# A change to a kernel

A Trainium2 kernel in raw Bass. Each change is traced through the code before it is run; then its result is given, and at the end why.

## The inputs

The reference program's inputs, by name, type and shape:

~~~text
L0_attn_x: float32 [16, 512, 128]
L0_attn_W_in: float32 [128, 512]
L0_attn_W_xp: float32 [256, 129]
L0_attn_W_B: float32 [64, 256]
L0_attn_W_C: float32 [64, 256]
L0_attn_W_out: float32 [256, 128]
L0_attn_D: float32 [256]
L0_attn_A_log: float32 []
L0_ffn_Wg: float32 [8, 128]
L0_ffn_ln_scale: float32 [8, 128]
L0_ffn_ln_bias: float32 [8, 128]
L0_ffn_W1: float32 [8, 128, 32]
L0_ffn_b1: float32 [8, 32]
L0_ffn_W2: float32 [8, 32, 128]
L0_ffn_b2: float32 [8, 128]
L1_attn_Wq: float32 [1024, 128]
L1_attn_Wk: float32 [1024, 128]
L1_attn_Wv: float32 [128, 128]
L1_attn_Wdl: float32 [192, 128]
L1_attn_Wdt: float32 [16, 128]
L1_attn_Wout: float32 [128, 128]
L1_attn_A_log: float32 [16]
L1_attn_dt_bias: float32 [16]
L1_attn_Lp: float32 [16, 12]
L1_attn_ln_g: float32 [128]
L1_attn_ln_b: float32 [128]
L1_ffn_wf: float32 [128, 128]
L1_ffn_uf: float32 [128, 128]
L1_ffn_bf: float32 [128]
L1_ffn_wi: float32 [128, 128]
L1_ffn_ui: float32 [128, 128]
L1_ffn_bi: float32 [128]
L1_ffn_wc: float32 [128, 128]
L1_ffn_uc: float32 [128, 128]
L1_ffn_bc: float32 [128]
L1_ffn_wo: float32 [128, 128]
L1_ffn_uo: float32 [128, 128]
L1_ffn_bo: float32 [128]
L1_ffn_in_c: float32 [128]
~~~

## The kernel

This version passes the check below. Parts that the changes do not touch are left out, as marked.

~~~python
import numpy as np
B, T, D = 16, 512, 128
TILES = T // 128
INNER, STATE = 256, 64
E, HID = 8, 32
H, HS, HD = 16, 64, 8
LEVELS = 10
CHUNK = 32
NODES = 32
EPS = 1e-5
BIG = 1e30
def _weight_columns():
# ... lines 13 to 30 left out
        at += width
    return out, at
def build(nc, x, weights, consts, out):
    import concourse.bass as bass
    from concourse import mybir
    from contextlib import ExitStack
    fp32, bf16, fp32r = mybir.dt.float32, mybir.dt.bfloat16, mybir.dt.float32r
    ACT, ALU, AX = mybir.ActivationFunctionType, mybir.AluOpType, mybir.AxisListType
    wat, wwidth = _offsets(_weight_columns())
    cat, cwidth = _offsets(_const_columns())
    with ExitStack() as ctx:
        def sb(name, cols, dt=fp32, rows=128):
            return ctx.enter_context(nc.sbuf_tensor(name, [rows, cols], dt))
        def psum(name):
            return ctx.enter_context(nc.psum_tensor(name, [128, 512], fp32))
        def sem(name):
            return ctx.enter_context(nc.semaphore(name))
        kept = wat["WinT"][0]
        W = sb("W", kept)
        K = sb("K", cwidth)
        def w(name, a=0, b=None, rows=128):
            at, width = wat[name]
            t = W if at < kept else gx
            at -= 0 if at < kept else kept
            return t[0:rows, at + a:at + (width if b is None else b)]
        def k(name, a=0, b=None, rows=128):
            at, width = cat[name]
            return K[0:rows, at + a:at + (width if b is None else b)]
        def tile(t, n, width=128):
            return t[:, n * width:(n + 1) * width]
        ident = k("ident")
        MBC = sb("MBC", 2 * INNER)
        MB, MC = MBC[:, 0:INNER], MBC[:, INNER:2 * INNER]
        Mdelta = sb("Mdelta", 128)
        Gh = sb("Gh", H * 128, fp32r)
        Gl = sb("Gl", H * 128, fp32r)
        GT = sb("GT", H * 128)
        gates_xh = sb("gates_xh", 3 * D, fp32r)
        gates_xl = sb("gates_xl", 3 * D, fp32r)
        bias_u = sb("bias_u", 2)
        neg_a0 = sb("neg_a0", 1)
        neg_a1 = sb("neg_a1", H)
        expert_b = sb("expert_b", 4 * E * HID, bf16)
        b2_b = sb("b2_b", 4 * D, bf16)
        rank = sb("rank", E)
        ones = sb("ones", 1)
        upto = sb("upto", 128)
        xin = sb("xin", T)
        st0 = sb("st0", TILES * 6)
        mv0 = sb("mv0", TILES * 2)
        sm0 = sb("sm0", 8 * TILES)
        xn = sb("xn", T)
        xh = sb("xh", T)
        xnT = sb("xnT", T)
        xhT = sb("xhT", T)
        sp0 = sb("sp0", T)
        decay0 = sb("decay0", T)
        xi = sb("xi", 2 * T)
        y = sb("y", 2 * T)
        th = sb("th", 2 * T)
        gelu = sb("gelu", 2 * T)
        lgT = sb("lgT", 128)
        oh = sb("oh", 128)
        ohT = lgT
        lv = sb("lv", 4 * 128 + 64)
        mask_b = sb("mask_b", 128, bf16)
        oh_b = sb("oh_b", 128, bf16)
        x1 = sb("x1", T)
        st1 = sb("st1", TILES * 6)
        mv1 = sb("mv1", TILES * 2)
        sm1 = sb("sm1", 2 * TILES)
        st2 = sb("st2", TILES * 6)
        mv2 = sb("mv2", TILES * 2)
        sm2 = sb("sm2", 2 * TILES)
        skip = sb("skip", T)
        xn1 = sb("xn1", T)
        x1T = sb("x1T", T)
        x1P = sb("x1P", T)
        VDW = 432
        vdw = sb("vdw", TILES * VDW)
        lam = sb("lam", TILES * 160)
        x1Th = sb("x1Th", T, fp32r)
        x1Tl = sb("x1Tl", T, fp32r)
        cgt = sb("cgt", 64)
        lev = sb("lev", 256)
        e4 = sb("e4", 320)
        neg_ident = sb("neg_ident", 128)
        hide = sb("hide", 1)
        alpha = sb("alpha", 256)
        gx = sb("gx", H * T)
        pair = sb("pair", TILES * 512)
        nodesT = sb("nodesT", TILES * 512)
        lam_own = sb("lam_own", 64 * 6)
        member = sb("member", NODES)
        left_t = sb("left_t", 128)
        rbit = sb("rbit", 5)
        ones_to = sb("ones_to", 6)
        own_coef = sb("own_coef", 6)
        vp = sb("vp", 2048)
        vbd = sb("vbd", TILES * 512)
        rs = sb("rs", 2048)
        ms = sb("ms", 2048)
        nodes = ms
        yt, ytT, ob = rs[:, 0:T], rs[:, T:2 * T], skip
        tf, ti, tg = ms[:, 0:T], ms[:, T:2 * T], rs[:, 3 * T:4 * T]
        ym = sb("ym", 2 * 512)
        dts = pair[:, 0:10 * 64]
        lvs = sb("lvs", 128)
        cell = sb("cell", T)
        hx_dram = nc.dram_tensor("hx_scratch", (B, 128, T), fp32, kind="Internal").ap()
        res_dram = nc.dram_tensor("res_scratch", (B, 128, T), fp32, kind="Internal").ap()
        res = sb("res", T)
        WQ, WK = w("Wq"), w("Wk")
        POOL_ADDS = 9
        spare = sb("spare", 2 * T)
        free = [tile(t, n, T) for t in (y, gelu, xi, th) for n in range(2)] \
            + [t[:, :] for t in (xnT, xhT, xn, xh, xin, decay0, MBC)] \
            + [w("Win"), W[:, wat["Wout0"][0]:wat["b2"][0]], tile(spare, 0, T), tile(spare, 1, T)]
        end_hx = free[0:9] + [tile(vp, n, T) for n in range(4)] \
            + [cell[:, :], W[:, wat["gates_c"][0]:wat["gates_c"][0] + T], free[18]]
        end_res = free[9:18] + [tile(GT, n, T) for n in range(4)] + [lam[:, 0:T], res[:, :], x1[:, :]]
        c_out = sp0
        P0 = [psum(f"p0_{n}") for n in range(3)]
        P1 = [psum(f"p1_{n}") for n in range(5)]
        names = """ident_loaded front_loaded products_loaded consts_loaded heads_loaded loaded folded setup_ps setup_ev bias_ready G_ps G_ready Gh_ready Gl_ready gates_xh_ready gates_xl_ready
            x_loaded st0_ready mv0_ready ln0_steps r0_ready vr_steps q0_ready rr_ready xn_ready xh_ready
            xnT_ps xhT_ps xnT_ready xhT_ready logit_ps top1_steps ohT_ready delta_ps sp0_steps delta_ready decay0_ready
            xi0_ps xi1_ps xi0_ready xi1_ready b0_ps b1_ps bx0_ready bx1_ready h0_ready h1_ready
            c0_ps c1_ps ch0_ready ch1_ready yd0_ready yd1_ready z0_ps z1_ps th0_ready th1_ready
            sz0_ready sz1_ready y0_ready y1_ready u0_ps u1_ps g0_ready g1_ready out0_ps x1_ready
            st1_ready mv1_ready ln1_ready r1_ready xn1_ready x1T_ps x1T_ready x1P_ready x1Th_ready x1Tl_ready vdw_ps vdw_ready hx_stored
            lam_steps lam_ready dt_in dt_act dt_steps g_ready cgT_ps cgt_ready cgc_ps
            lev_abs e4_ready alpha_steps vp_ready r_ps r_copied m_ps m_copied
            gx_ps gx_copied cgrow_ready diff_ready diff_abs decay_ready own_steps lamx_ready nodes_ready nodesT_ready
            s_ps lam_ps dlam_ready w_ready vbd_zero vbd_ready y1_ps ym_ready y2_ps lev_ps lev_ready levsum_ready
            yt_ready ytT_ps ytT_ready wo_ps ob_ready st2_ready mv2_ready ln2_ready r2_ready n_ready
            res_init skip_ready ng_ready res_ready res_stored f_ps i_ps g_ps tf_ready ti_ready tg_ready ig_ready c_ready
            cp_ps cp_ready end_loaded0 end_loaded1 end_loaded2 end_sum end_tanh end_add end_pool_add end_stored""".split()
        R = {n: sem(n) for n in names}
        def later(i, n=0):
            return not (isinstance(i, int) and i == 0 and n == 0)
        def view(ap, spec, **sizes):
            return ap.rearrange(spec, **sizes)
        def spread(ap, shape):
            return ap.broadcast_to(shape)
        def head_bank(h):
            return P1[(2 + h) % 5] if h < 4 else P1[(3, 4, 0)[(h - 4) % 3]]
        block = ctx.enter_context(nc.Block())
        def schedule(eng, first, stages, last):
            first()
            stages(0, 1)
            with eng.Fori(1, B - 1) as i:
                stages(i, i + 1)
            last()
        @block.sync
        def _(sp):
            def first():
                load_x(0)
                heads, rest, front = wat["Wq"][0], cat["sel6"][0], wat["Wvdw"][0]
                sp.dma_start(K[:, 0:rest], consts[:, 0:rest]).then_inc(R["ident_loaded"], 16)
                sp.dma_start(W[:, 0:front], weights[:, 0:front]).then_inc(R["front_loaded"], 16)
                sp.dma_start(gx[:, 0:heads - kept], weights[:, kept:heads]).then_inc(R["products_loaded"], 16)
                sp.dma_start(K[:, rest:cwidth], consts[:, rest:cwidth]).then_inc(R["consts_loaded"], 16)
                sp.dma_start(gx[:, heads - kept:wwidth - kept], weights[:, heads:wwidth]).then_inc(R["heads_loaded"], 16)
                sp.dma_start(W[:, front:kept], weights[:, front:kept]).then_inc(R["loaded"], 16)
            def load_x(j):
                if later(j):
                    sp.wait_ge(R["x1_ready"], j)
                src = x[j:j + 1] if isinstance(j, int) else x[bass.ds(j, 1)]
                sp.dma_start(view(xin[:, :], "p (a k d) -> p a k d", a=1, d=D),
                             view(src, "a (k p) d -> p a k d", p=128)).then_inc(R["x_loaded"], 16)
            def row(dram, b):
                return view(dram[b:b + 1] if isinstance(b, int) else dram[bass.ds(b, 1)], "a p n -> p (a n)")
            def store_hx(i):
                sp.wait_ge(R["vdw_ready"], 4 * i + 4)
                sp.dma_start(view(row(hx_dram, i), "p (k d) -> p k d", d=D),
                             view(vdw[:, :], "p (k c) -> p k c", k=TILES)[:, :, 144:272]).then_inc(R["hx_stored"], 16)
            def store_res(i):
                sp.wait_ge(R["res_ready"], i + 1)
                sp.dma_start(row(res_dram, i), res[:, :]).then_inc(R["res_stored"], 16)
            def load(group, hx, rs):
                for b in range(*hx):
                    sp.dma_start(end_hx[b], row(hx_dram, b)).then_inc(R[f"end_loaded{group}"], 16)
                for b in range(*rs):
                    sp.dma_start(end_res[b], row(res_dram, b)).then_inc(R[f"end_loaded{group}"], 16)
            def stages(i, j):
                if j is not None:
                    load_x(j)
                if later(i):
                    store_res(i - 1)
                store_hx(i)
            def store(b, end_view, src):
                sp.dma_start(view(out[b], "(k p) d -> p k d", p=128)[:, end_view], view(src, "p (k d) -> p k d", d=D)[:, end_view])\
                    .then_inc(R["end_stored"], 16)
            def last():
                sp.wait_ge(R["res_stored"], 16 * (B - 2))
                sp.wait_ge(R["hx_stored"], 16 * (B - 1))
                sp.wait_ge(R["x1_ready"], B)
                sp.wait_ge(R["u1_ps"], B)
                load(0, (0, 9), (0, 9))
                sp.wait_ge(R["cp_ps"], 1)
                load(1, (13, 15), (0, 0))
                sp.wait_ge(R["r_ps"], 4 * B)
                load(1, (9, 13), (0, 0))
                sp.wait_ge(R["nodes_ready"], B)
                sp.wait_ge(R["alpha_steps"], B)
                load(2, (0, 0), (13, 14))
                sp.wait_ge(R["m_ps"], 4 * B)
                load(2, (0, 0), (9, 13))
                whole = slice(0, TILES)
                for b in range(POOL_ADDS):
                    sp.wait_ge(R["end_pool_add"], b + 1)
                    store(b, whole, end_hx[b])
                for b in range(POOL_ADDS, B - 1):
                    sp.wait_ge(R["end_add"], b + 1 - POOL_ADDS)
                    store(b, whole, end_hx[b])
                for half in range(2):
                    sp.wait_ge(R["end_add"], B - POOL_ADDS + 1 + half)
                    store(B - 1, slice(2 * half, 2 * half + 2), end_hx[B - 1])
                sp.wait_ge(R["end_stored"], 16 * (B + 1))
            schedule(sp, first, stages, last)
        @block.tensor
        def _(pe):
            def delta_weights():
                pe.wait_ge(R["front_loaded"], 16)
                pe.wait_ge(R["products_loaded"], 16)
                for q in range(2):
                    mm = pe.matmul(P1[1][:, 0:128], w("WinT", 128 * q, 128 * q + 128),
                                   spread(w("wdelta", q, q + 1), [128, 128]), start=(q == 0), stop=(q == 1))
                mm.then_inc(R["setup_ps"], 1)
            def expert_bias():
                for e in range(E):
                    mm = pe.matmul(P1[0][32 * (e % 4):32 * (e % 4) + 32, e // 4:e // 4 + 1],
                                   w("W1", HID * e, HID * e + HID), w("lnb", e, e + 1), start=True, stop=True)
                pe.wait_ge(R["consts_loaded"], 16)
                rows, at, width = k("ident", 0, 32, 32), cat["expert"][0], E * HID + 3
                for c in range(4):
                    to = slice(32 * c, 32 * c + 32)
                    pe.matmul(P1[0][to, 2:2 + width], rows, K[0:32, at:at + width], start=True, stop=True)
                    mm = pe.matmul(P1[0][to, 2 + width:2 + width + D], rows, w("b2", rows=32), start=True, stop=True)
                mm.then_inc(R["setup_ps"], 1)
            def inner_products():
# ... lines 273 to 351 left out
            def logits(j):
# ... lines 353 to 356 left out
                pe.wait_ge(R["xnT_ready"], j + 1)
                for c in range(4):
                    mm = pe.matmul(P0[2][32 * c:32 * c + 32, 0:128], w("WgT"), tile(xnT, c), start=True, stop=True)
                mm.then_inc(R["logit_ps"], 1)
            def deltas(j):
                pe.matmul(P0[0][:, :], Mdelta[:, :], xnT[:, :], start=True, stop=True).then_inc(R["delta_ps"], 1)
            def project(j, bank, free, value, lhs, done):
                pe.wait_ge(R[free], value)
                pe.matmul(P0[bank][:, :], lhs, xnT[:, :], start=True, stop=True).then_inc(R[done], 1)
# ... lines 366 to 413 left out
            def values(j):
                pe.wait_ge(R["x1T_ready"], j + 1)
                for n, free in enumerate(("dlam_ready", "ym_ready", "yt_ready", "x1Th_ready")):
                    if n == 0 and not later(j):
                        pe.wait_ge(R["G_ready"], 8)
                    if n == 3:
                        pe.wait_ge(R[free], j + 1)
                    elif later(j):
                        pe.wait_ge(R[free], 4 * j)
# ... lines 423 to 479 left out
            def node_matrices(i):
# ... lines 481 to 483 left out
                for g in range(4):
# ... lines 485 to 489 left out
                    for a in range(4):
                        h = 4 * g + a
                        mm = pe.matmul(bank[:, 120 * a:120 * a + 120], tile(GT, h),
# ... lines 493 to 566 left out
            def recurrence(i, j, n):
# ... lines 568 to 571 left out
                free, done = ("g0_ready", "g1_ready", "x1_ready")[n], ("f_ps", "i_ps", "g_ps")[n]
                pe.wait_ge(R[free], B if j is None else j + 1)
# ... lines 574 to 694 left out
        def _(act):
# ... lines 696 to 701 left out
            def scan_weights():
                for n, dst in enumerate((MB, MC)):
                    act.wait_ge(R["setup_ps"], 4 + n)
                    act.activation(dst[:, :], P1[2 - n][:, 0:256], ACT.Copy).then_inc(R["setup_ev"], 1)
            def fold_heads(order, m):
                act.wait_ge(R["G_ps"], order + 1)
                act.activation(tile((pair, GT)[m % 2], m // 2, 512), P1[(0, 1, 3, 4)[order % 4]][:, :], ACT.Copy,
                               scale=HS ** -0.5).then_inc(R["G_ready"], 1)
            def heads_high_part():
                act.wait_ge(R["G_ready"], 4)
                for half in range(2):
                    act.activation(tile(Gh, half, 1024), tile(pair, half, 1024), ACT.Copy).then_inc(R["Gh_ready"], 1)
            def first():
# ... lines 715 to 720 left out
                turned_n(0)
                act.wait_ge(R["setup_ps"], 1)
                act.activation(Mdelta[:, :], P1[1][:, 0:128], ACT.Copy).then_inc(R["setup_ev"], 1)
                turned_h(0)
                delta(0)
                act.wait_ge(R["setup_ps"], 3)
                for n in range(2):
                    cp = act.activation(tile(y, n, 512), P1[3 + n][:, :], ACT.Copy)
                cp.then_inc(R["setup_ev"], 1)
                xi_copy(0)
                act.wait_ge(R["setup_ev"], 2)
                decay(0)
                fold_heads(0, 0)
                scan_weights()
                gelus()
                fold_heads(1, 2)
                gate_tanh(0, 0)
                fold_heads(2, 4)
                gate_tanh(0, 1)
                fold_heads(3, 6)
                gate_gelu(0, 0)
                gate_gelu(0, 1)
                logs()
                act.wait_ge(R["heads_loaded"], 16)
                act.activation(gates_xh[:, :], w("gates_x"), ACT.Copy).then_inc(R["gates_xh_ready"], 1)
                heads_high_part()
                act.wait_ge(R["loaded"], 16)
                act.activation(neg_a1[:, :], w("A1"), ACT.Exp).then_inc(R["setup_ev"], 1)
                act.mul(w("uo"), w("uo"), 0.5)
                fold_heads(4, 1)
                fold_heads(5, 3)
                rstd(0, mv1[:, :], sm1, "mv1_ready", "ln1_ready", "r1_ready")
                fold_heads(6, 5)
                fold_heads(7, 7)
                turned1(0)
                chunk_order(0)
                high_part(0)
            def rstd0(j):
                act.wait_ge(R["mv0_ready"], j + 1)
                act.activation(sm0[:, 0:4], view(mv0[:, :], "p (k s) -> p k s", s=2)[:, :, 1], ACT.Ln, bias=EPS)\
                    .then_inc(R["ln0_steps"], 1)
                act.wait_ge(R["ln0_steps"], 2 * j + 1)
                act.activation(sm0[:, 4:8], sm0[:, 0:4], ACT.Exp, scale=-0.5).then_inc(R["r0_ready"], 1)
                act.wait_ge(R["vr_steps"], 2 * j + 2)
                act.activation(sm0[:, 16:20], sm0[:, 12:16], ACT.Ln, bias=EPS).then_inc(R["ln0_steps"], 1)
                act.wait_ge(R["ln0_steps"], 2 * j + 2)
                act.activation(sm0[:, 20:24], sm0[:, 16:20], ACT.Exp, scale=-0.5).then_inc(R["q0_ready"], 1)
            def turned_n(j):
                if later(j):
                    act.wait_ge(R["z1_ps"], j)
                act.wait_ge(R["xnT_ps"], j + 1)
                act.activation(xnT[:, :], P0[0][:, :], ACT.Copy).then_inc(R["xnT_ready"], 1)
            def turned_h(j):
                if later(j):
                    act.wait_ge(R["u1_ps"], j)
                act.wait_ge(R["xhT_ps"], j + 1)
                act.activation(xhT[:, :], P0[1][:, :], ACT.Copy).then_inc(R["xhT_ready"], 1)
            def delta(j):
                act.wait_ge(R["delta_ps"], j + 1)
                if later(j):
                    act.wait_ge(R["delta_ready"], j)
                act.activation(sp0[:, :], P0[0][:, :], ACT.Abs).then_inc(R["sp0_steps"], 1)
                act.wait_ge(R["sp0_steps"], 3 * j + 1)
                act.activation(sp0[:, :], sp0[:, :], ACT.Exp, scale=-1.0).then_inc(R["sp0_steps"], 1)
                act.wait_ge(R["sp0_steps"], 3 * j + 2)
                act.activation(sp0[:, :], sp0[:, :], ACT.Ln, bias=1.0).then_inc(R["sp0_steps"], 1)
            def decay(j):
                act.wait_ge(R["delta_ready"], j + 1)
                act.activation(decay0[:, :], decay0[:, :], ACT.Exp, scale=neg_a0[:, 0:1]).then_inc(R["decay0_ready"], 1)
            def xi_copy(j):
                if later(j):
                    act.wait_ge(R["yd1_ready"], j)
                for q, bank in ((0, 1), (1, 2)):
                    act.wait_ge(R[f"xi{q}_ps"], j + 1)
                    act.activation(tile(xi, q, T), P0[bank][:, :], ACT.Copy).then_inc(R[f"xi{q}_ready"], 1)
            def gate_tanh(j, q):
                if later(j):
                    act.wait_ge(R[f"y{q}_ready"], j)
                act.wait_ge(R[f"z{q}_ps"], j + 1)
                act.activation(tile(th, q, T), P0[1 + q][:, :], ACT.Tanh, scale=0.5).then_inc(R[f"th{q}_ready"], 1)
            def gate_gelu(j, q):
                if q == 0 and later(j):
                    act.wait_ge(R["out0_ps"], j)
                act.wait_ge(R[f"u{q}_ps"], j + 1)
                act.activation(tile(gelu, q, T), P0[q][:, :], ACT.Gelu, bias=bias_u[:, q:q + 1])\
                    .then_inc(R[f"g{q}_ready"], 1)
            def rstd(i, mv, sm, ready, ln, done):
                act.wait_ge(R[ready], i + 1)
                act.activation(sm[:, 0:4], view(mv, "p (k s) -> p k s", s=2)[:, :, 1], ACT.Ln, bias=EPS)\
                    .then_inc(R[ln], 1)
                act.wait_ge(R[ln], i + 1)
                act.activation(sm[:, 4:8], sm[:, 0:4], ACT.Exp, scale=-0.5).then_inc(R[done], 1)
            def rstd2(i):
                rstd(i, mv2[:, :], sm2, "mv2_ready", "ln2_ready", "r2_ready")
            def turned1(i):
                if later(i):
                    act.wait_ge(R["lev_ps"], 4 * i)
                act.wait_ge(R["x1T_ps"], i + 1)
                act.activation(x1T[:, :], P1[0][:, :], ACT.Copy).then_inc(R["x1T_ready"], 1)
            def chunk_order(i):
                if later(i):
                    act.wait_ge(R["vdw_ps"], 4 * i)
                act.wait_ge(R["x1T_ps"], i + 1)
                act.activation(view(x1P[:, :], "p (c k t) -> p c k t", c=4, k=TILES),
                               view(P1[0][:, :], "p (k c t) -> p c k t", k=TILES, c=4), ACT.Copy).then_inc(R["x1P_ready"], 1)
            def high_part(i):
# ... lines 827 to 829 left out
                act.activation(x1Th[:, :], P1[0][:, :], ACT.Copy).then_inc(R["x1Th_ready"], 1)
            def values(i):
# ... lines 832 to 837 left out
                for n in range(TILES):
                    act.wait_ge(R["vdw_ps"], 4 * i + n + 1)
                    act.activation(tile(vdw, n, VDW), P1[(2 + n) % 5][:, 0:VDW], ACT.Copy)\
                        .then_inc(R["vdw_ready"], 1)
            def heads(i, a, b):
                for h in range(a, b):
# ... lines 844 to 847 left out
                    act.activation(tile(gx, h, T), head_bank(h)[:, :], ACT.Copy).then_inc(R["gx_copied"], 1)
# ... lines 849 to 855 left out
            def lam_logs(i):
# ... lines 857 to 861 left out
                act.activation(view(lam[:, :], "p (k c) -> p k c", k=TILES),
# ... lines 863 to 865 left out
                act.activation(lam[:, :], lam[:, :], ACT.Exp, scale=-1.0).then_inc(R["lam_steps"], 1)
                act.wait_ge(R["lam_steps"], 3 * i + 2)
                act.activation(lam[:, :], lam[:, :], ACT.Ln, bias=1.0).then_inc(R["lam_steps"], 1)
            def own_values(i):
# ... lines 870 to 873 left out
                for c in range(4):
                    p = slice(32 * c, 32 * c + 32)
                    cp = act.activation(view(vbd[p, :], "p (n g c v) -> p n g c v", n=TILES, g=4, c=4)[:, :, :, c],
                                        view(view(vdw[p, :], "p (n c) -> p n c", n=TILES)[:, :, 0:128],
                                             "p n (g v) -> p n g v", g=4), ACT.Copy)
# ... lines 879 to 897 left out
            def left_halves(i, a, b):
# ... lines 899 to 902 left out
                for n in range(a, b):
                    cols = 384 if n == 3 else 512
                    act.wait_ge(R["r_ps"], 4 * i + n + 1)
                    act.activation(rs[:, 512 * n:512 * n + cols], P1[(3, 0, 4, 3)[n]][:, 0:cols], ACT.Copy)\
                        .then_inc(R["r_copied"], 1)
            def node_matrices(i):
                act.wait_ge(R["nodesT_ready"], i + 1)
                for g in range(4):
# ... lines 911 to 913 left out
                    for a in range(4):
                        cp = act.activation(dst[:, a], src[:, a], ACT.Copy)
                    cp.then_inc(R["m_copied"], 1)
            def project_out(i):
                act.wait_ge(R["ytT_ps"], i + 1)
                act.activation(ytT[:, :], P1[1][:, :], ACT.Copy).then_inc(R["ytT_ready"], 1)
# ... lines 920 to 1029 left out
        def _(dve):
# ... lines 1031 to 1035 left out
            def expert_weights():
# ... lines 1037 to 1042 left out
                dve.tensor_tensor(bias_u[:, :], P1[0][:, 0:2], w("b1"), ALU.add).then_inc(R["bias_ready"], 1)
# ... lines 1044 to 1049 left out
            def expert_sums():
# ... lines 1051 to 1054 left out
                for n in range(3):
# ... lines 1056 to 1059 left out
                    step(dve.scalar_tensor_tensor(total, part, b2_part[:, n:n + 1], total, ALU.mult, ALU.add))
                step(dve.tensor_tensor(view(b2_b[:, :], "p (c d) -> p c d", c=4), spread(total.unsqueeze(1), [128, 4, D]),
                                       spread(k("own_chunk").unsqueeze(2), [128, 4, D]), ALU.mult))
            def later_weights():
                step(dve.tensor_tensor_scan(upto[:, :], spread(ones[:, 0:1], [128, 128]), ident, 0.0, ALU.mult, ALU.add))
# ... lines 1065 to 1075 left out
            def node_vectors():
                step(dve.transpose(left_t[:, :], k("left")))
                step(dve.tensor_reduce(member[:, :], view(left_t[:, :], "p (c n) -> p n c", c=4), AX.X, ALU.add))
                step(dve.tensor_tensor(member[:, :], member[:, :], k("right"), ALU.add))
                at = 0
                for level in range(5, 0, -1):
                    count = CHUNK >> level
                    last = dve.tensor_reduce(rbit[:, level - 1:level], k("right", at, at + count), AX.X, ALU.add)
# ... lines 1084 to 1089 left out
                step(dve.scalar_tensor_tensor(own_coef[:, 0:5], ones_to[:, 1:6], -2.0, ones_to[:, 0:5], ALU.mult, ALU.add))
                step(dve.tensor_copy(own_coef[:, 5:6], ones_to[:, 5:6]))
                left = view(k("left"), "p (c s) -> p c s", c=4)
                step(dve.scalar_tensor_tensor(left, spread(k("own_chunk").unsqueeze(2), [128, 4, CHUNK]), k("diag", 31, 32),
                                              left, ALU.mult, ALU.add))
# ... lines 1095 to 1157 left out
                dve.tensor_tensor(sm0[:, 24:28], sm0[:, 20:24], sm0[:, 4:8], ALU.mult).then_inc(R["rr_ready"], 1)
# ... lines 1159 to 1192 left out
            def delta(j):
# ... lines 1194 to 1196 left out
                dve.scalar_tensor_tensor(decay0[:, :], P0[0][:, :], 0.0, sp0[:, :], ALU.max, ALU.add)\
# ... lines 1198 to 1206 left out
            def scans(j):
                dve.wait_ge(R["decay0_ready"], j + 1)
                for q in range(2):
                    dve.wait_ge(R[f"bx{q}_ready"], j + 1)
                    dve.tensor_tensor_scan(tile(y, q, T), decay0[:, :], tile(y, q, T), 0.0, ALU.mult, ALU.add)\
# ... lines 1212 to 1218 left out
            def gate0(j, q):
                dve.wait_ge(R[f"th{q}_ready"], j + 1)
                dve.scalar_tensor_tensor(tile(th, q, T), tile(th, q, T), 1.0, P0[1 + q][:, :], ALU.add, ALU.mult)\
                    .then_inc(R[f"sz{q}_ready"], 1)
                dve.wait_ge(R[f"ch{q}_ready"], j + 1)
                dve.scalar_tensor_tensor(tile(y, q, T), tile(xi, q, T), w("Dskip", q, q + 1), tile(y, q, T),
                                         ALU.mult, ALU.add).then_inc(R[f"yd{q}_ready"], 1)
# ... lines 1226 to 1229 left out
            def sum0(j):
# ... lines 1231 to 1233 left out
                dve.tensor_tensor(x1[:, :], P0[2][:, :], xin[:, :], ALU.add).then_inc(R["x1_ready"], 1)
            def norm1(i):
                dve.wait_ge(R["x1_ready"], i + 1)
                stats(x1, st1, mv1, "st1_ready", "mv1_ready", i)
# ... lines 1238 to 1241 left out
                normalise(xn1, x1, mv1, sm1[:, 4:8]).then_inc(R["xn1_ready"], 1)
# ... lines 1243 to 1245 left out
            def gate_inputs(i):
# ... lines 1247 to 1251 left out
                dve.tensor_tensor(heads(c(0)), view(vdw[:, :], "p (k c) -> p k c", k=TILES)[:, :, 128:144],
                                  spread(w("dtb").unsqueeze(1), [128, TILES, H]), ALU.add).then_inc(R["dt_in"], 1)
            def gates1(i):
# ... lines 1255 to 1257 left out
                dve.tensor_scalar(c(4), c(2), 1.0, 1.0, ALU.add, ALU.subtract).then_inc(R["dt_steps"], 1)
                dve.wait_ge(R["dt_act"], 3 * i + 3)
                dve.wait_ge(R["dt_steps"], 6 * i + 1)
                dve.scalar_tensor_tensor(c(5), c(4), 0.0, c(4), ALU.is_equal, ALU.add).then_inc(R["dt_steps"], 1)
                dve.scalar_tensor_tensor(c(6), c(4), 0.0, c(3), ALU.is_equal, ALU.add)
# ... lines 1263 to 1269 left out
                dve.scalar_tensor_tensor(c(8), c(0), 0.0, c(7), ALU.max, ALU.add).then_inc(R["dt_steps"], 1)
# ... lines 1271 to 1273 left out
            def lam_sum(i):
                dve.wait_ge(R["lam_steps"], 3 * i + 3)
                l = view(lam[:, :], "p (k c) -> p k c", k=TILES)
                dve.scalar_tensor_tensor(l, view(vdw[:, :], "p (k c) -> p k c", k=TILES)[:, :, 272:432], 0.0, l,
                                         ALU.max, ALU.add).then_inc(R["lam_ready"], 1)
            def low_levels():
                return view(view(lam[:, :], "p (k c) -> p k c", k=TILES)[:, :, 64:160], "p k (h l) -> p k h l", l=6)
            def fold_own(i):
# ... lines 1282 to 1291 left out
                dve.tensor_tensor(l[:, :, :, 1:6], l[:, :, :, 1:6], own[:, :, :, 0:5], ALU.add).then_inc(R["lamx_ready"], 1)
# ... lines 1293 to 1317 left out
            def level_weights(i):
                high = view(view(lam[:, :], "p (k c) -> p k c", k=TILES)[:, :, 0:64], "p k (l h) -> p l k h", h=H)
# ... lines 1320 to 1351 left out
            def level_sum(i, n):
# ... lines 1353 to 1365 left out
                dve.tensor_reduce(lvs[:, :], view(lv[:, 0:128 * count], "p (l v) -> p v l", l=count), AX.X, ALU.add)\
# ... lines 1367 to 1375 left out
            def tile_sum(i, n):
# ... lines 1377 to 1381 left out
                dve.tensor_tensor(tile(yt, n), lvs[:, :], P1[4][:, 0:128], ALU.add).then_inc(R["yt_ready"], 1)
            def attention_out(i):
                dve.wait_ge(R["wo_ps"], i + 1)
                dve.wait_ge(R["skip_ready"], i + 1)
                dve.tensor_tensor(ob[:, :], P1[1][:, :], skip[:, :], ALU.add).then_inc(R["ob_ready"], 1)
# ... lines 1387 to 1389 left out
            def norm2(i):
                dve.wait_ge(R["r2_ready"], i + 1)
                normalise(skip, ob, mv2, sm2[:, 4:8]).then_inc(R["n_ready"], 1)
            def recurrence(i):
# ... lines 1394 to 1396 left out
                dve.scalar_tensor_tensor(tf[:, :], tf[:, :], 1.0, cell[:, :], ALU.add, ALU.mult)
                dve.wait_ge(R["tg_ready"], i + 1)
                dve.wait_ge(R["ti_ready"], i + 1)
                dve.scalar_tensor_tensor(ti[:, :], ti[:, :], 1.0, tg[:, :], ALU.add, ALU.mult).then_inc(R["ig_ready"], 1)
                dve.wait_ge(R["ig_ready"], i + 1)
                dve.wait_ge(R["g_ps"], i + 1)
                dve.scalar_tensor_tensor(cell[:, :], tf[:, :], 0.5, ti[:, :], ALU.mult, ALU.add).then_inc(R["c_ready"], 1)
            def cell_out():
                dve.wait_ge(R["cp_ps"], 1)
                dve.tensor_tensor(view(c_out[:, :], "p (k d) -> p k d", d=D), view(P0[0][:, :], "p (k d) -> p k d", d=D),
                                  spread(w("bo").unsqueeze(1), [128, TILES, D]), ALU.add).then_inc(R["cp_ready"], 1)
            def end_add(b):
                dve.wait_ge(R["end_tanh"], b + 1)
                if b == POOL_ADDS:
                    dve.wait_ge(R["end_loaded2"], 16 * 5)
                if b == B - 2:
                    dve.wait_ge(R["res_ready"], B - 1)
                if b == B - 1:
                    dve.wait_ge(R["res_init"], B)
                dve.tensor_tensor(end_hx[b], P0[b % 3][:, :], end_res[b], ALU.add).then_inc(R["end_add"], 1)
            def stages(i, j):
                if j is not None:
                    norm0(j)
                if i is not None:
                    gate_inputs(i)
                if j is not None:
                    second_norm0(j)
                if i is not None:
                    gates1(i)
                    if later(i):
                        attention_out(i - 1)
                    token_sums(i)
                    token_rows(i)
                    pair_differences(i)
                if j is not None:
                    turn_logits(j)
                if i is not None:
                    lam_sum(i)
                    fold_own(i)
                if j is not None:
                    delta(j)
                if i is not None:
                    node_lams(i)
                    node_rows(i)
                if j is not None:
                    scan_inputs(j)
                    scans(j)
                if i is not None:
                    pair_lams(i, 0)
                    pair_weights(i, 0)
                    pair_lams(i, 1)
                    if later(i):
                        stats2(i - 1)
                    pair_lams(i, 2)
                    pair_lams(i, 3)
                if j is not None:
                    scan_outs(j)
                    top1(j)
                if i is not None:
                    level_weights(i)
                if i is not None:
                    own_heads(i, 0)
                    pair_weights(i, 1)
                    if later(i):
                        norm2(i - 1)
                    level_sum(i, 0)
                    tile_sum(i, 0)
                if j is not None:
                    gate0(j, 0)
                if i is not None:
                    own_heads(i, 1)
                    pair_weights(i, 2)
                    level_sum(i, 1)
                    tile_sum(i, 1)
                if j is not None:
                    gate0(j, 1)
                if i is not None:
                    own_heads(i, 2)
                    level_sum(i, 2)
                    pair_weights(i, 3)
                    tile_sum(i, 2)
                    level_sum(i, 3)
                if j is not None:
                    sum0(j)
                    norm1(j)
                if i is not None:
                    own_heads(i, 3)
                    tile_sum(i, 3)
                if j is not None:
                    low_part(j)
                if i is not None and j is not None:
                    recurrence(i)
            def last_attention_out():
                dve.wait_ge(R["wo_ps"], B)
                dve.wait_ge(R["res_ready"], B - 1)
                dve.tensor_tensor(ob[:, :], P1[1][:, :], xn1[:, :], ALU.add).then_inc(R["ob_ready"], 1)
            def last_norm():
                dve.wait_ge(R["mv2_ready"], B)
                for n in range(TILES):
                    last = dve.scalar_tensor_tensor(tile(skip, n), tile(ob, n), mv2[:, 2 * n:2 * n + 1], w("lng"),
                                                    ALU.subtract, ALU.mult)
                last.then_inc(R["n_ready"], 1)
                dve.wait_ge(R["r2_ready"], B)
                dve.wait_ge(R["n_ready"], B)
                dve.wait_ge(R["end_add"], B - POOL_ADDS)
                for n in range(TILES):
                    done = dve.scalar_tensor_tensor(tile(end_hx[B - 1], n), tile(skip, n), sm2[:, 4 + n:5 + n],
                                                    tile(end_hx[B - 1], n), ALU.mult, ALU.add)
                    if n % 2 == 1:
                        done.then_inc(R["end_add"], 1)
            def last():
                i = B - 1
                attention_out(i - 1)
                gate_inputs(i)
                stats2(i - 1)
                gates1(i)
                norm2(i - 1)
                token_sums(i)
                token_rows(i)
                pair_differences(i)
                lam_sum(i)
                fold_own(i)
                recurrence(i)
                dve.wait_ge(R["c_ready"], B)
                node_lams(i)
                node_rows(i)
                cell_out()
                pair_lams(i, 0)
                pair_weights(i, 0)
                for n in range(1, TILES):
                    pair_lams(i, n)
                level_weights(i)
                own_heads(i, 0)
                pair_weights(i, 1)
                level_sum(i, 0)
                tile_sum(i, 0)
                own_heads(i, 1)
                pair_weights(i, 2)
                level_sum(i, 1)
                tile_sum(i, 1)
                end_add(POOL_ADDS)
                own_heads(i, 2)
                pair_weights(i, 3)
                level_sum(i, 2)
                tile_sum(i, 2)
                end_add(POOL_ADDS + 1)
                level_sum(i, 3)
                own_heads(i, 3)
                end_add(POOL_ADDS + 2)
                tile_sum(i, 3)
                for b in range(POOL_ADDS + 3, B):
                    end_add(b)
                last_attention_out()
                stats2(i)
                last_norm()
            schedule(dve, first, stages, last)
        @block.gpsimd
        def _(pool):
            def residual(j):
                pool.wait_ge(R["x1_ready"], j + 1)
                if later(j):
                    pool.wait_ge(R["res_stored"], 16 * j)
                pool.tensor_tensor(view(res[:, :], "p (k d) -> p k d", d=D), view(x1[:, :], "p (k d) -> p k d", d=D),
                                   spread(w("lnbias").unsqueeze(1), [128, TILES, D]), ALU.add).then_inc(R["res_init"], 1)
            def level_values(i):
                if later(i):
                    pool.wait_ge(R["r_ps"], 4 * i)
                pool.wait_ge(R["e4_ready"], i + 1)
                at = 0
                for n, runs in enumerate((((0, 4),), ((0, 2), (3, 1)), ((0, 3),), ((0, 2),))):
                    v = view(vdw[:, VDW * n:VDW * n + 128], "p (h e) -> p h e", e=HD)
                    e = view(e4[:, 64:320], "p (l k h) -> p k l h", l=4, k=TILES)[:, n]
                    for level, count in runs:
                        last = pool.tensor_tensor(view(vp[:, at:at + 128 * count], "p (s h e) -> p s h e", s=count, e=HD),
                                                  spread(v.unsqueeze(1), [128, count, H, HD]),
                                                  spread(e[:, level:level + count].unsqueeze(3), [128, count, H, HD]),
                                                  ALU.mult)
                        at += 128 * count
                last.then_inc(R["vp_ready"], 1)
            def keep_skip(i):
                pool.wait_ge(R["loaded"], 16)
                if later(i):
                    pool.wait_ge(R["ob_ready"], i)
                pool.tensor_copy(skip[:, :], xn1[:, :]).then_inc(R["skip_ready"], 1)
            def finish(i):
                pool.wait_ge(R["n_ready"], i + 1)
                pool.tensor_tensor(view(skip[:, :], "p (k d) -> p k d", d=D), view(skip[:, :], "p (k d) -> p k d", d=D),
                                   spread(w("lng").unsqueeze(1), [128, TILES, D]), ALU.mult).then_inc(R["ng_ready"], 1)
                pool.wait_ge(R["ng_ready"], i + 1)
                pool.tensor_tensor(res[:, :], res[:, :], skip[:, :], ALU.add).then_inc(R["res_ready"], 1)
            def last_residual():
                pool.wait_ge(R["x1_ready"], B)
                pool.wait_ge(R["xn1_ready"], B)
                pool.tensor_tensor(view(x1[:, :], "p (k d) -> p k d", d=D), view(x1[:, :], "p (k d) -> p k d", d=D),
                                   spread(w("lnbias").unsqueeze(1), [128, TILES, D]), ALU.add).then_inc(R["res_init"], 1)
            def end_sum(b):
                rows = lambda ap: view(ap, "p (k d) -> p k d", d=D)
                hx = view(vdw[:, :], "p (k c) -> p k c", k=TILES)[:, :, 144:272] if b == B - 1 else rows(end_hx[b])
                pool.tensor_tensor(rows(end_hx[b]), hx, rows(c_out[:, :]), ALU.add).then_inc(R["end_sum"], 1)
            def end_add(b):
                pool.wait_ge(R["end_tanh"], b + 1)
                pool.tensor_tensor(end_hx[b], end_hx[b], end_res[b], ALU.add).then_inc(R["end_pool_add"], 1)
            def last():
                i = B - 1
                finish(i - 1)
                level_values(i)
                last_residual()
                pool.wait_ge(R["nodes_ready"], B)
                pool.wait_ge(R["cp_ready"], 1)
                pool.wait_ge(R["end_loaded0"], 16 * 18)
                for b in range(9):
                    end_sum(b)
                pool.wait_ge(R["end_loaded1"], 16 * 6)
                for b in range(9, B):
                    end_sum(b)
                for b in range(POOL_ADDS):
                    end_add(b)
            def stages(i, j):
                level_values(i)
                if later(i):
                    finish(i - 1)
                residual(i)
                keep_skip(i)
            schedule(pool, lambda: pool.memset(vbd[:, :], 0.0).then_inc(R["vbd_zero"], 1),
                     stages, last)
def _columns_of(a, rows=128):
    n = a.shape[0] // rows
    return a.reshape(n, rows, -1).transpose(1, 0, 2).reshape(rows, -1)
def _pack(columns, parts):
    at, width = _offsets(columns)
    out = np.zeros((128, width), np.float32)
    for name, a in parts.items():
        out[:a.shape[0], at[name][0]:at[name][0] + a.shape[1]] = a
    return out
def _consts():
    p = np.arange(128)
    q, c = p % CHUNK, p // CHUNK
    ident = np.eye(128, dtype=np.float32)
    end6, end7 = 64 * (p // 64) + 31, np.full(128, 63)
    left = np.zeros((128, 128), np.float32)
    right = np.zeros((128, NODES), np.float32)
# ... lines 1638 to 1715 left out
~~~

## The check

Each version is built for the chip and then run in the instruction-level simulator with its race detector on. The run must end, and the outputs must be finite and agree with the reference within bounds. A version can fail by a data race, a semaphore race, a deadlock, NaN or inf, wrong values, a read of memory that it has not written, or a refusal by the build. The simulator fills memory that was never written with NaN and refuses most reads of bytes that still belong to an earlier tile.

## Change 1, to the kernel above

~~~diff
--- before.py
+++ after.py
@@ -79,7 +79,11 @@
         st0 = sb("st0", TILES * 6)
         mv0 = sb("mv0", TILES * 2)
         sm0 = sb("sm0", 8 * TILES)
+        with nc.sbuf_tensor("xnTl", [128, T], fp32r) as xnTl:
+            pass
         xn = sb("xn", T)
+        with nc.sbuf_tensor("xnTh", [128, T], fp32r) as xnTh:
+            pass
         xh = sb("xh", T)
         xnT = sb("xnT", T)
         xhT = sb("xhT", T)
@@ -770,6 +774,8 @@
                     act.wait_ge(R["z1_ps"], j)
                 act.wait_ge(R["xnT_ps"], j + 1)
                 act.activation(xnT[:, :], P0[0][:, :], ACT.Copy).then_inc(R["xnT_ready"], 1)
+                act.wait_ge(R["xnT_ready"], j + 1)
+                act.activation(xnTh[:, :], xnT[:, :], ACT.Copy)
             def turned_h(j):
                 if later(j):
                     act.wait_ge(R["u1_ps"], j)
~~~

### Trace

1. The diff, hunk by hunk.
 - Hunk 1a opens and closes `xnTl`, [128, 512] fp32r, just before `xn = sb("xn", T)`. It touches SBUF layout only.
 - Hunk 1b opens and closes `xnTh`, same shape, just before `xh = sb("xh", T)`.
 - Hunk 2, in ACT's `turned_n(j)`, adds `act.wait_ge(R["xnT_ready"], j + 1)` and an activation Copy from `xnT` to `xnTh`, with no increment. No new semaphore and no PSUM bank.

2. Which bytes do the two new names own? `sb` enters a tensor into the long-lived `ctx`. The new `with` blocks contain only `pass`, so each tensor is released at once. Each is 512 × 4 = 2048 bytes per partition. The next request is `xn` (512 fp32, 2048 bytes), and after the second block `xh` (2048 bytes). The freed range goes to the next request, here of equal size, so `xnTl` lies on `xn` and `xnTh` lies on `xh`, byte for byte. Net growth is zero, so space is not in question.

3. Is `xnTl` harmful? No printed line reads or writes it. Its effect ends at allocation.

4. Is the new instruction legal? ACT reads fp32 SBUF and writes fp32r SBUF through Copy. `act.activation(tile(Gh, half, 1024), tile(pair, half, 1024), ACT.Copy)` is the same form with the same dtypes. The shapes are equal. Its source `xnT` is written by the preceding activation, which increments `xnT_ready`.

5. Is the wait sound? Trip j=0: the copy from `P0[0]` raises `xnT_ready` to 1, and the wait asks for 1. Middle trip j=7: the count reaches 8, and the wait asks for 8. Last trip j=15: 16 and 16. In the printed lines only this one ACT instruction increments it, and it precedes the wait. No deadlock and no ambiguous count; the same-engine read after write on `xnT` is ordered.

6. The destination is then the open point: `xnTh` is `xh`. Who uses `xh`? The names list gives `xn_ready xh_ready` and then `xnT_ps xhT_ps`. ACT's `turned_h(j)` waits `R["xhT_ps"], j + 1` and copies `P0[1]` into `xhT`, the turned form of `xh`. So VectorE fills `xh` and TensorE reads it to make `P0[1]`. The lines issuing those two are left out.

7. What orders the new write after that read? Before it, `turned_n(j)` waits `z1_ps >= j` (for j > 0), `xnT_ps >= j+1` and `xnT_ready >= j+1`. All three concern `xn`, `xnT` or earlier work. ACT's wait on `xhT_ps` stands only in `turned_h(j)`, later on the same queue. In `first()`, `turned_n(0)` comes first, then the `setup_ps` wait and the `Mdelta` copy, then `turned_h(0)`. At j=0 the new copy may start once `xnT_ps` is 1, with `xhT_ps` possibly still 0.

8. Could the producer of `xh` be ordered instead? `rstd0(j)` gives `r0_ready` first and `q0_ready` later. VectorE then forms `sm0[:, 24:28]` from `sm0[:, 20:24]` and signals `rr_ready`. The stage list has `norm0(j)`, then `second_norm0(j)`, which suggests that `xh` carries the second scale and is finished later than `xn`. ACT waits for neither `rr_ready` nor `xh_ready` here, so VectorE's write of `xh` may itself be unordered with the new ACT write.

9. Is there an escape? TensorE completes matmuls in program order, as the Trainium skill's TensorE page states. If every `xh` transpose were issued before the last `xn` transpose, `xnT_ps` would cover both. That order is left out. The order of names and of ACT's consumers points the other way: `xn` first, into bank 0, then `xh`, into bank 1. The Trainium skill's overview calls engines independent, with unsynced access to the same memory a hazard.

10. Other reuse. `xn` and `xh` return in `free` for the end loads. Those wait for `u1_ps >= B`, by which time ACT has passed `turned_h(B-1)`, whose output the u products use. That side closes. No printed line reads `xnTh` as data, so the copy's value matters only as damage to `xh`.

11. Weighing. The layout, dtype and wait close. The open access is ACT's write to `xnTh`, the bytes of `xh`, against VectorE's fill and TensorE's transpose of `xh` in the same trip. The printed waits cover only `xn`'s transpose. Wrong values could follow, but the unordered access would be met first, already at j=0. The forecast is a data race on `xh`; the remaining doubt is the unseen transpose order.

Verdict before the run: it fails with a data race (chance of passing: 12 in 100).

### Result

The version failed with a data race.

~~~text
RaceCondition: Single-core race (core 0)
WRITE(xnTh) without proper synchronization with prior op WRITE(xh) which is DVE instruction #16, but this WRITE is only synchronized with DVE instructions through #14.
Prior Instruction I-2091 : DVE TensorScalarPtr wait:S[rr_ready]>=1 out=[dt.float32@xh_set:[[512, 128], [1, 128]]] in=[dt.float32@xin_set:[[512, 128], [1, 128]], dt.float32@mv0_set:[[8, 128], [1, 1]], dt.float32@sm0_set+24:[[32, 128], [1, 1]]] op0=AluOpType.subtract reverse0=False op1=AluOpType.mult reverse1=False apply_transpose=False is_tensor_scalar_addr=False is_scalar_tensor_tensor=False is_tensor_tensor_scan=False negate_second_output=False 
Current Instruction I-1390 : ACT Activation wait:S[xnT_ready]>=1 out=[dt.float32r@xnTh_set:[[512, 128], [1, 512]]] in=[dt.float32@xnT_set:[[512, 128], [1, 512]], 0, 1, 0] func=ActivationFunctionType.Copy 
~~~

## Trying a fix

Steps 6 to 8 found it: the copy waiting for `S[xnT_ready]>=1` (I-1390) writes `xnTh` over `xh`, whose DVE write (I-2091, instruction #16, after `rr_ready`) it does not follow; its waits reach DVE only through #14. The destination must be dead once `xnT_ps` arrives. `xn` likely is, so the names swap places.

~~~diff
--- before.py
+++ after.py
@@ -80,8 +80,8 @@
         mv0 = sb("mv0", TILES * 2)
         sm0 = sb("sm0", 8 * TILES)
-        with nc.sbuf_tensor("xnTl", [128, T], fp32r) as xnTl:
+        with nc.sbuf_tensor("xnTh", [128, T], fp32r) as xnTh:
             pass
         xn = sb("xn", T)
-        with nc.sbuf_tensor("xnTh", [128, T], fp32r) as xnTh:
+        with nc.sbuf_tensor("xnTl", [128, T], fp32r) as xnTl:
             pass
         xh = sb("xh", T)
~~~

`xnTh` now covers `xn`, and `turned_n(j)` waits for `xnT_ps` at `j + 1` before writing there. The next fill of `xn` likely waits for `r0_ready`, which ACT raises later in its queue; the end loads wait for `u1_ps`, behind `turned_h`. I-2091 reads `xin`, not `xn`. Space and counts stay unchanged. The remaining risk is a left-out later reader of `xn` or a weaker wait before its refill. Chance of passing: 88 in 100.

The patched version passed the check.

The run found no access to `xn` that clashes with the copy once `xnTh` lies on it; no chip run was made. The patch cures the fault and keeps the copy, its wait and both names. It gives up the layout: `xnTl` now lies on `xh`, and no printed line uses it, so that half is untested. That `xn` is dead after `xnT_ps`, and refilled behind `r0_ready`, was guessed from left-out lines; the pass agrees.

## Why change 1 failed

The rule comes from the message and the allocation code: two writes to the same bytes by different engines need an order between them, whatever names they go by. Before the change no printed ACT line wrote `xh`, so the waits of `turned_n(j)` did not have to cover VectorE's write of it.

A chip could be harmed: the Trainium skill's architecture page says engines are independent and unsynced access to the same memory is a real hazard. If the copy lands after the DVE write of `xh` and before `xh` is turned, TensorE turns `xn`'s transpose instead of `xh`'s own data, and `xhT` is made from that (not run).

The trace in hindsight. Steps 2, 6, 7 and 8 decide the case, and they hold. Steps 6 and 8 inferred from names and the stage list that VectorE fills `xh` later than `xn`, because the issuing lines are left out; the message shows that VectorE writes `xh` with the second scale, since the write waits for `rr_ready>=1` and reads `sm0_set+24`, and that this write, #16, comes after the #14 that the copy's waits reach. That TensorE turns `xh` into `P0[1]` stays inferred. Step 9's doubt about the order of transposes is settled too: had TensorE waited for `xh` and turned it before `xnT_ps`, the chain would have reached that write. The race with TensorE's read of `xh`, named in step 11, is not reported; in the patched version the copy no longer touches `xh`.

To carry over. When a change opens a tensor in a `with` block that closes before its use, find every later allocation that takes its bytes. Then check that each write through the old name is ordered with every read and write of the new owner, that each read through the old name is ordered with every write of the new owner, and that neither name's write lands on data of the other that is still to be read.
